# A change to a kernel

A Trainium2 kernel in raw Bass. Each change is traced through the code before it is run; then its result is given, and at the end why.

## The inputs

From the reference program:

~~~python
kernel_name = 'mk_macaron_d2_jaxref_r4_a1a2ec'
~~~

The reference program's inputs, by name, type and shape:

~~~text
L0_attn_x: float32 [8, 512, 256]
L0_attn_Wv: float32 [256, 256]
L0_attn_Wk: float32 [256, 256]
L0_attn_bk: float32 [256]
L0_attn_Wq: float32 [256, 256]
L0_attn_bq: float32 [256]
L0_attn_Wo: float32 [256, 256]
L0_ffn_w_gate: float32 [704, 256]
L0_ffn_w_up: float32 [704, 256]
L0_ffn_w_down: float32 [256, 704]
L1_attn_wq: float32 [256, 256]
L1_attn_aq: float32 [16, 256]
L1_attn_bq: float32 [256, 16]
L1_attn_wk: float32 [256, 256]
L1_attn_ak: float32 [16, 256]
L1_attn_bk: float32 [256, 16]
L1_attn_wv: float32 [256, 256]
L1_attn_av: float32 [16, 256]
L1_attn_bv: float32 [256, 16]
L1_attn_wo: float32 [256, 256]
L1_attn_ao: float32 [16, 256]
L1_attn_bo: float32 [256, 16]
L1_ffn_gamma_x: float32 [256]
L1_ffn_gamma_slot: float32 [256]
L1_ffn_slot_embeds: float32 [8, 128, 256]
L1_ffn_w1: float32 [256, 1024]
L1_ffn_w2: float32 [1024, 256]
~~~

## The kernel

This version passes the check below. Parts that the changes do not touch are left out, as marked.

~~~python
from contextlib import ExitStack
import numpy as np
import concourse.bass as bass
from concourse import mybir
B, T, D, P = 8, 512, 256, 128
NT = T // P
F, FC = 704, 6
FH = F // 2
NS, HID = 1024, 1024
NH, HD = 16, 16
DECAY = 0.99
BETA = DECAY ** P
C_ID, C_ROW, C_MASK, C_VB, C_NEG = 0, 128, 256, 384, 385
C_ALL = 513
DEBUG = []
LAB = ['']
def shape_constants():
    i = np.arange(P, dtype=np.float64)
    c = np.zeros((P, C_ALL), np.float64)
    c[:, C_ID:C_ID + P] = np.eye(P)
    c[:, C_ROW:C_ROW + P] = DECAY ** i[None, :]
    c[:, C_MASK:C_MASK + P] = np.where(i[:, None] <= i[None, :], DECAY ** (-i[:, None]), 0.0)
    c[:, C_VB] = DECAY * DECAY ** (P - 1 - i)
    c[:, C_NEG:C_NEG + P] = np.where(i[None, :] <= i[:, None], 0.0, -1e30)
    return c.astype(np.float32)
class Node:
    __slots__ = ("en", "fn", "deps", "sem", "by", "value", "cost", "end", "lab", "start")
    def __init__(self, en, fn, deps, sem, by, value=None):
        self.en, self.fn, self.deps, self.sem, self.by, self.value = en, fn, deps, sem, by, value
        self.lab = LAB[0]
class Cost:
    def __init__(self, en):
        self.en = en
    def each(self, out, rate):
        n = 1
        for d in out.shape[1:]:
            n *= d
        return n * rate
    def matmul(self, out, l, r, **kw):
        return self.each(out, 1.72 if l.dtype == mybir.dt.float32 else 0.43) + 3
    def transpose(self, out, src, ident):
        return 58
    def activation(self, out, *args, **kw):
        return 230 + self.each(out, 0.84)
    def vec(self, out, rate=1.05):
        if self.en == "pool":
            return 120 + self.each(out, 3.0)
        return 80 + self.each(out, rate)
    def tensor_copy(self, out, *args):
        return self.vec(out)
    def tensor_tensor(self, *args):
        return self.vec(args[0])
    def tensor_scalar(self, out, *args):
        return self.vec(out, 0.55)
    def scalar_tensor_tensor(self, out, *args):
        return self.vec(out)
    def tensor_reduce(self, out, src, *args, **kw):
        return self.vec(src)
    def reciprocal(self, out, *args):
        return self.vec(out)
    def bn_stats(self, out, src):
        return self.vec(src)
    def bn_aggr(self, out, src):
        return self.vec(src)
    def memset(self, out, *args):
        return self.vec(out)
    def dma_start(self, *args, **kw):
        return 600
ENGINES = ("pe", "act", "dve", "pool", "sp")
class Program:
    def __init__(self, nc, ctx):
        self.nc, self.ctx = nc, ctx
        self.sem = {n: ctx.enter_context(nc.semaphore("s_" + n)) for n in ENGINES}
        self.chains = {}
        self.dma_count = {}
        self.chain = None
    def on(self, chain):
        self.chain = self.chains.setdefault(chain, {n: [] for n in ENGINES})
    def op(self, en, fn, *deps, sig=True):
        n = Node(en, fn, flat(deps), en if sig else None, 1)
        self.chain[en].append(n)
        return n
    def dma(self, sem, fn, *deps):
        if sem not in self.sem:
            self.sem[sem] = self.ctx.enter_context(self.nc.semaphore("d_" + sem))
            self.dma_count[sem] = 0
        self.dma_count[sem] += 16
        n = Node("sp", fn, flat(deps), sem, 16, self.dma_count[sem])
        self.chain["sp"].append(n)
        return n
    def mark(self):
        out = []
        for n in ("pe", "act", "dve", "pool"):
            if self.chain[n]:
                last = self.chain[n][-1]
                last.sem = last.sem or n
                out.append(last)
        return out
    def merge(self, names):
        cost = {n: Cost(n) for n in ENGINES}
        at = {(c, n): 0 for c in names for n in ENGINES}
        free = {n: 0.0 for n in ENGINES}
        self.queue = {n: [] for n in ENGINES}
        for c in names:
            for n in ENGINES:
                for x in self.chains[c][n]:
                    x.end = None
        left = sum(len(self.chains[c][n]) for c in names for n in ENGINES)
        while left:
            best = None
            for rank, c in enumerate(names):
                for n in ENGINES:
                    q, i = self.chains[c][n], at[c, n]
                    if i >= len(q):
                        continue
                    start = free[n]
                    for d in q[i].deps:
                        if d.end is None:
                            start = None
                            break
                        if d.end > start:
                            start = d.end
                    if start is not None and (best is None or (start, rank) < best[0]):
                        best = ((start, rank), c, n, q[i])
            (start, _), c, n, x = best
            t = x.fn(cost[n]) if x.fn else 0
            free[n] = start + t
            x.start, x.cost = start, t
            x.end = start + t + (2000 if n == "sp" else 180 if n == "pe" else 100)
            self.queue[n].append(x)
            at[c, n] += 1
            left -= 1
        for n in ENGINES:
            v = 0
            for x in self.queue[n]:
                if x.sem == n:
                    v += 1
                    x.value = v
        return max(free.values())
    def play(self, en, eng):
        seen = {}
        for x in self.queue[en]:
# ... lines 143 to 149 left out
            if x.fn is not None:
                ins = x.fn(eng)
                if x.sem:
                    ins.then_inc(self.sem[x.sem], x.by)
def flat(x):
    if x is None:
        return []
    if isinstance(x, Node):
        return [x]
    return [t for y in x for t in flat(y)]
class Buf:
    def __init__(self, t):
        self.t = t
        self.rd = []
    def __getitem__(self, k):
        return self.t[k]
class Ring:
    def __init__(self, bufs):
        self.bufs, self.n = bufs, 0
    def take(self):
        b = self.bufs[self.n % len(self.bufs)]
        self.n += 1
        return b
def build(nc, a):
    f32, f32r, bf16, f16, u32 = (mybir.dt.float32, mybir.dt.float32r, mybir.dt.bfloat16,
                                 mybir.dt.float16, mybir.dt.uint32)
    ALU, ACT, AX = mybir.AluOpType, mybir.ActivationFunctionType, mybir.AxisListType.X
    ctx = ExitStack()
    with ctx:
        g = Program(nc, ctx)
        op, dma = g.op, g.dma
        def alloc(st, name, shape, dt):
            return Buf(st.enter_context(nc.sbuf_tensor(name, shape, dt)))
        def bc(ap, n):
            return ap.unsqueeze(len(ap.shape)).broadcast_to(list(ap.shape) + [n])
        cst = alloc(ctx, "cst", [P, C_ALL], f32)
        idb = alloc(ctx, "idb", [P, 2, P], bf16)
# ... lines 187 to 191 left out
        ident = cst[:, C_ID:C_ID + P]
        psum = ctx.enter_context(nc.psum_tensor("psum", [P, 8, 512], f32))
        def banks(lo, n, k):
            out = []
            for i in range(lo, lo + n, k):
                b = Buf(psum)
                b.i, b.k = i, k
                out.append(b)
            return Ring(out)
        def free_after(ring, *toks):
            for b in ring.bufs:
                b.rd = [[y.rd for y in z.bufs] if isinstance(z, Ring) else z for z in toks]
            return ring
        def pv(b):
            return psum[:, b.i:b.i + b.k, :].rearrange("p a n -> p (a n)")
        def layout_F0(st):
            return {"wgu": [alloc(st, f"wgu{s}", [P, 2, 2 * F], f32r) for s in "hl"],
                    "wd": [alloc(st, f"wd{s}", [P, FC, D], f32r) for s in "hl"]}
        def layout_F0_work(st, c, w):
            r = dict(w)
            r["xh"] = alloc(st, f"f0xh{c}", [P, 2, D], f32)
            r["xT"] = [alloc(st, f"f0xT{s}{c}", [P, 2, 2 * P], f32r) for s in "hl"]
            r["h"] = alloc(st, f"f0h{c}", [P, FC * P], f32)
            r["Y"] = alloc(st, f"f0Y{c}", [P, F], f32)
            r["M"] = alloc(st, f"f0M{c}", [P, F], f32)
            r["hT"] = [alloc(st, f"f0hT{s}{c}", [P, FC * P], f32r) for s in "hl"]
            r["sc"] = alloc(st, f"f0sc{c}", [P, 2, F // 16], f32)
            return r
        def layout_A0(st):
# ... lines 221 to 231 left out
            r["vf"] = Ring([alloc(st, f"a0vf{i}", [P, 2, D], f32) for i in range(2)])
            r["v"] = Ring([[alloc(st, f"a0v{s}{i}", [P, 2, D], f32r) for s in "hl"] for i in range(2)])
            r["af"] = Ring([alloc(st, f"a0af{i}", [P, P], f32) for i in range(2)])
            r["a"] = Ring([[alloc(st, f"a0a{s}{i}", [P, P], f32r) for s in "hl"] for i in range(2)])
            r["S"] = alloc(st, "a0S", [P, 2, D], f32)
            r["Sr"] = Ring([[alloc(st, f"a0S{s}{i}", [P, 2, D], f32r) for s in "hl"] for i in range(2)])
            r["yT"] = [alloc(st, f"a0yT{s}", [P, 2, T], f32r) for s in "hl"]
            return r
        def layout_A1(st):
            r = {}
            for n in ("q", "k", "v", "o"):
                r["w" + n] = [alloc(st, f"a1w{n}{s}", [P, 2, D], f32r) for s in "hl"]
            r["xh"] = alloc(st, "a1xh", [P, NT, D], f32)
            r["xT"] = [alloc(st, f"a1xT{s}", [P, 2, T], f32r) for s in "hl"]
            r["st"] = Ring([[alloc(st, f"a1st{s}{i}", [P, T], f16) for s in "hl"] for i in range(2)])
            r["Q"] = alloc(st, "a1Q", [P, 8, T], f16)
            r["K"] = alloc(st, "a1K", [P, 8, T], f16)
            flatv = alloc(st, "a1V", [P, NT * NH * 49], bf16)
            r["V"] = Buf(flatv[:, :].rearrange("p (t h n) -> p t h n", t=NT, h=NH))
            r["vw"] = flatv[:, 0:3072].bitcast(f32).rearrange("p (a n) -> p a n", a=3)
            r["P"] = Ring([alloc(st, f"a1P{i}", [P, T], f32) for i in range(3)])
            r["PT"] = Ring([alloc(st, f"a1PT{i}", [P, 2, T], f16) for i in range(2)])
            r["nm"] = Ring([alloc(st, f"a1nm{i}", [P, 1], f32) for i in range(6)])
            r["ri"] = Ring([alloc(st, f"a1ri{i}", [P, 8], f32) for i in range(2)])
            return r
        def layout_F1(st):
            r = {}
            r["se"] = [alloc(st, f"f1se{s}", [P, 2, NS], f16) for s in "hl"]
            r["w1"] = [alloc(st, f"f1w1{s}", [P, 2, HID], f16) for s in "hl"]
            r["w2"] = [alloc(st, f"f1w2{s}", [P, 8, D], f16) for s in "hl"]
            r["gx"] = Buf(cst[:, C_ROW:C_ROW + D])
            r["xn"] = [alloc(st, f"f1xn{s}", [P, NT, D], f16) for s in "hl"]
            r["xT"] = [alloc(st, f"f1xT{s}", [P, 2, T], f16) for s in "hl"]
            r["L"] = alloc(st, "f1L", [P, NT, NS], f32)
            r["e1"] = Ring([[alloc(st, f"f1e{s}{i}", [P, NT, 2 * P], f16) for s in "hl"] for i in range(2)])
            r["eT"] = [alloc(st, f"f1eT{s}", [P, 8, T], f16) for s in "hl"]
            r["d"] = Ring([alloc(st, f"f1d{i}", [P, 2, 512], f32) for i in range(2)])
            r["sl"] = [alloc(st, f"f1sl{s}", [P, 2, NS], f16) for s in "hl"]
            r["slrd"] = [None] * 4
            r["g"] = Ring([alloc(st, f"f1g{i}", [P, 2, 2 * P], f32) for i in range(2)])
            r["hT"] = [alloc(st, f"f1hT{s}", [P, 8, 2 * P], f16) for s in "hl"]
            r["pr"] = [alloc(st, f"f1pr{s}", [P, 8, D], f16) for s in "hl"]
            r["ms"] = alloc(st, "f1ms", [P, NT], f32)
            r["s2"] = Ring([alloc(st, f"f1s2{i}", [P, 2, NT], f32) for i in range(2)])
            r["mn"] = alloc(st, "f1mn", [P, 8], f32)
            r["s1"] = alloc(st, "f1s1", [P, 2, 8], f32)
            return r
        st1, st2, st3 = ExitStack(), ExitStack(), ExitStack()
        w0 = layout_F0(st1)
        FA = layout_F0_work(st1, "A", w0)
        FCW = layout_F0_work(st2, "C", w0)
# ... lines 283 to 285 left out
        A1 = layout_A1(st3)
        F1 = layout_F1(st3)
        def mm(out, l, r, start, stop):
            return lambda e: e.matmul(out, l, r, start=start, stop=stop)
        def group(out, terms, *deps, more=None):
            tok = None
            for n, (l, r) in enumerate(terms):
                last = n == len(terms) - 1
                tok = op("pe", mm(out, l, r, n == 0, last and more is None), *(deps if n == 0 else ()),
                         sig=last and more is None)
            if more is not None:
                tok = op("pe", mm(*more, False, True))
            return tok
        def three(lh, ll, rh, rl):
            return [(lh, rh), (lh, rl), (ll, rh)]
        def tr(out, src, *deps, sig=False):
            n = src.shape[0]
            return op("pe", lambda e: e.transpose(out, src, ident[:n, :n]), *deps, sig=sig)
        def split(src, hi, lo, *deps, scale=None, hi_en="act"):
            h32 = hi.bitcast(f32) if hi.dtype == f32r else hi
            if scale is None:
                th = (op("act", lambda e: e.activation(hi, src, ACT.Copy), *deps) if hi_en == "act" else
                      op(hi_en, lambda e: e.tensor_copy(hi, src), *deps))
                tl = op("dve", lambda e: e.tensor_tensor(lo, src, h32, ALU.subtract), th, *deps)
            else:
                th = op("act", lambda e: e.activation(hi, src, ACT.Copy, scale=scale), *deps)
                tl = op("dve", lambda e: e.scalar_tensor_tensor(lo, src, scale, h32, ALU.mult, ALU.subtract), th, *deps)
            return [th, tl]
        g.on("B")
        t_cst = dma("cst", lambda e: e.dma_start(cst[:, :], a["consts"]))
        x_d = a["L0_attn_x"].rearrange("b (t p) d -> p b t d", p=P)
        o_d = a["out"].rearrange("b (t p) d -> p b t d", p=P)
        xt = []
        for b in range(B):
            t = dma(f"x{b}", lambda e, b=b: e.dma_start(x[:, b, :, :], x_d[:, b, :, :]))
            xt.append([t] * NT)
        t_pw = [op("pool", lambda e: e.memset(pw[:, 0:4], -0.5)), op("pool", lambda e: e.memset(pw[:, 4:8], 0.5))]
        t_id1 = op("dve", lambda e: e.tensor_copy(idb[:, 0, :], cst[:, C_ID:C_ID + P]), t_cst)
        t_id2 = op("dve", lambda e: e.tensor_copy(idb[:, 1, :], cst[:, C_NEG:C_NEG + P]), t_cst)
        for c in "ABCD":
            g.on(c)
            op("pe", None, t_cst, sig=False)
        def layernorm(ch, b, xh, rms=False, tiles=range(NT)):
            st, mv, ve, rs = ln_small[ch]
            n = len(tiles)
            t_mv = []
            for i, t in enumerate(tiles):
                t1 = op("dve", lambda e, t=t, i=i: e.bn_stats(st[:, i, :], x[:, b, t, :]), xt[b][t], st.rd)
                t_mv.append(op("dve", lambda e, i=i: e.bn_aggr(mv[:, i, :], st[:, i, :]), t1, mv.rd))
            t2 = op("dve", lambda e: e.tensor_scalar(ve[:, 0, 0:n], mv[:, 0:n, 1], 1e-5, None, ALU.add), t_mv, ve.rd)
            t3 = op("pool", lambda e: e.tensor_tensor(rs[:, 0, 0:n], ve[:, 0, 0:n], pw[:, 0:n], ALU.pow), t2, t_pw, rs.rd)
            if rms:
                t4 = op("pool", lambda e: e.tensor_tensor(rs[:, 1, :], mv[:, :, 1], pw[:, 4:8], ALU.pow), t_mv, rs.rd)
                t5 = op("dve", lambda e: e.scalar_tensor_tensor(ve[:, 1, :], rs[:, 1, :], 16.0, rs[:, 0, :], ALU.mult, ALU.mult), t3, t4)
                t6 = op("dve", lambda e: e.tensor_scalar(ve[:, 1, :], ve[:, 1, :], 1e-12, None, ALU.max), t5)
                t7 = op("dve", lambda e: e.reciprocal(ve[:, 1, :], ve[:, 1, :]), t6)
                t3 = op("dve", lambda e: e.scalar_tensor_tensor(rs[:, 2, :], ve[:, 1, :], 16.0, rs[:, 0, :], ALU.mult, ALU.mult), t7)
            r = 2 if rms else 0
            out = []
            for i, t in enumerate(tiles):
                out.append(op("dve", lambda e, t=t, i=i: e.tensor_scalar(
                    xh[:, i, :], x[:, b, t, :], mv[:, i, 0:1], rs[:, r, i:i + 1], ALU.subtract, ALU.mult), t3, t_mv, xh.rd))
            st.rd, mv.rd, ve.rd, rs.rd = [t_mv, t2], [out, t3], [out, t3], [out]
            return out
        TIE = 1.0 - 2.0 ** -22
        def quant(src, dst, nb, Y, M, sc, *deps, mul_en="dve", n=P):
            s3 = src.rearrange("p (n k) -> p n k", k=16)
            d3 = dst.rearrange("p (n k) -> p n k", k=16)
            W = nb * 16
# ... lines 355 to 369 left out
        def ffn0_weights(R, ps, stage):
# ... lines 371 to 403 left out
            w0["ready"].extend(flat(toks))
        def ffn0(R, ch, ps, b, tp):
            xh, xT, h, hT, Y, M, sc = (R[k] for k in ("xh", "xT", "h", "hT", "Y", "M", "sc"))
            wg, wd = R["wgu"], R["wd"]
# ... lines 408 to 460 left out
        def attn0_weights(R, stage):
            toks = []
            for key, nm in (("q", "L0_attn_Wq"), ("k", "L0_attn_Wk"), ("v", "L0_attn_Wv"), ("o", "L0_attn_Wo")):
                st = stage.take()
                raw = st[:, :, 0:D]
                tl = dma("w" + key, lambda e, nm=nm, raw=raw: e.dma_start(raw, a[nm].rearrange("(k p) n -> p k n", p=P)), st.rd)
                st.rd = split(raw, R["w" + key][0][:, :, :], R["w" + key][1][:, :, :], tl)
                toks.append(st.rd)
            for i, nm in enumerate(("L0_attn_bq", "L0_attn_bk")):
                toks.append(dma("a0b", lambda e, i=i, nm=nm: e.dma_start(
                    R["bias"][:, i, :], a[nm].rearrange("(k p) -> p k", p=P), allow_slow_non_contiguous=True)))
            R["ready"] = toks
        def transposed(xh, xT, ps, t_xh, *deps):
            bk = ps.take()
            v = pv(bk)
            for k in range(2):
                for t in range(NT):
                    t_x = tr(v[:, k * T + t * P:k * T + (t + 1) * P], xh[:, t, k * P:(k + 1) * P], t_xh, bk.rd,
                             sig=k == 1 and t == NT - 1)
            xh.rd = [t_x]
            bk.rd = split(v.rearrange("p (k n) -> p k n", k=2), xT[0][:, :, :], xT[1][:, :, :], t_x, xT[0].rd, *deps)
            return bk.rd
        def proj_terms(W, xT, ns, ts_):
            out = []
            for k in range(2):
                out += three(W[0][:, k, ns], W[1][:, k, ns], xT[0][:, k, ts_], xT[1][:, k, ts_])
            return out
        def tok_terms(xT, W, ts_):
            out = []
            for k in range(2):
                out += three(xT[0][:, k, ts_], xT[1][:, k, ts_], W[0][:, k, :], W[1][:, k, :])
            return out
        def attn0(R, ch, ps, b):
# ... lines 494 to 520 left out
            S = R["S"]
# ... lines 522 to 597 left out
        WS = 64.0
        def ffn1_weights(R, ps, before):
            toks = []
            Lb = R["L"]
# ... lines 602 to 765 left out
        def ffn1_mlp(R, ps, b, t_sl, t_e2, s2, t_f):
# ... lines 767 to 801 left out
            for tp in range(2):
                bk = ps.take()
                v = pv(bk)
                for i in range(2):
                    ts_ = slice((2 * tp + i) * P, (2 * tp + i + 1) * P)
                    terms = []
                    for j in range(8):
                        terms += three(eT[0][:, j, ts_], eT[1][:, j, ts_], pr[0][:, j, :], pr[1][:, j, :])
                    to = group(v[:, i * D:(i + 1) * D], terms, t_e2, t_pr, bk.rd)
                for i in range(2):
                    t = 2 * tp + i
                    xt[b][t] = op("dve", lambda q, t=t, i=i, v=v: q.scalar_tensor_tensor(
                        x[:, b, t, :], v[:, i * D:(i + 1) * D], s2[:, 1, t:t + 1], x[:, b, t, :], ALU.mult, ALU.add), to, t_f)
                bk.rd = xt[b][2 * tp:2 * tp + 2]
            s2.rd = [xt[b]]
            eT[0].rd = [to]
            pr[0].rd = [to]
        def attn1_weights(R, ps, before):
            toks = []
            vw = R["vw"]
            for n, key in enumerate("qkvo"):
                w = R["P"].bufs[n % 3]
                w2 = w[:, :].rearrange("p (k d) -> p k d", k=2)
                bt = R["xh"][:, n, 0:32].rearrange("p (k r) -> p k r", k=2)
                at_ = vw[0:16, n % 3, :]
                tl = [dma("a1w" + key, lambda e, w2=w2, key=key: e.dma_start(w2, a["L1_attn_w" + key].rearrange("(k p) d -> p k d", p=P)), before, w.rd),
                      dma("a1w" + key, lambda e, bt=bt, key=key: e.dma_start(bt, a["L1_attn_b" + key].rearrange("(k p) r -> p k r", p=P)), before),
                      dma("a1w" + key, lambda e, at_=at_, key=key: e.dma_start(at_[:, 0:D], a["L1_attn_a" + key]), before, w.rd)]
                bk = ps.take()
                v = pv(bk)
                tb = []
                for k in range(2):
                    tb.append(tr(v[0:16, k * P:(k + 1) * P], bt[:, k, :], tl, bk.rd, sig=True))
                t1 = op("act", lambda e, v=v, at_=at_: e.activation(at_[:, D:2 * D], v[0:16, 0:D], ACT.Copy, scale=1.0 / 16.0), tb, before, w.rd)
                bk.rd = [t1]
                bk = ps.take()
                v = pv(bk)
                for k in range(2):
                    ks = slice(k * P, (k + 1) * P)
                    o = v[:, k * D:(k + 1) * D]
                    for m in range(2):
                        om = o[:, m * P:(m + 1) * P]
                        t = group(om, [(w2[:, m, ks], ident), (at_[:, ks], at_[:, D + m * P:D + (m + 1) * P])], tl, t1, bk.rd)
                w.rd = [t]
                W = R["w" + key]
                src = v.rearrange("p (k n) -> p k n", k=2)
                bk.rd = split(src, W[0][:, :, :], W[1][:, :, :], t, before)
                toks.append(bk.rd)
            t1 = op("dve", lambda e: e.memset(R["V"][:, :, :, 48:49], 1.0), before, toks)
            toks.append(t1)
            R["ready"] = toks
            R["xh"].rd = [toks]
            for pb in R["P"].bufs:
                pb.rd = [toks]
        def attn1(R, ch, pss, b):
            rdy = R["ready"]
            sring, tring, cring = pss
            xT, Q, K, V = R["xT"], R["Q"], R["K"], R["V"]
            t_xh = layernorm(ch, b, R["xh"])
            t_xT = []
            for k in range(2):
                bk = sring.take()
                v = pv(bk)
                for t in range(NT):
                    tt = tr(v[:, t * P:(t + 1) * P], R["xh"][:, t, k * P:(k + 1) * P], t_xh, bk.rd, sig=t == NT - 1)
                bk.rd = split(v, xT[0][:, k, :], xT[1][:, k, :], tt, xT[0].rd, rdy)
                t_xT.append(bk.rd)
            R["xh"].rd = [tt]
            t_qk = {}
            for c in range(2):
                for key, dst, kinds in (("q", Q, (0, 1, 0)), ("k", K, (0, 0, 1))):
                    bk = sring.take()
                    v = pv(bk)
                    tg = group(v, proj_terms(R["w" + key], xT, slice(c * P, (c + 1) * P), slice(0, T)), t_xT, bk.rd)
                    st = R["st"].take()
                    bk.rd = ts_ = split(v, st[0][:, :], st[1][:, :], tg, st[0].rd, scale=0.25 if key == "q" else None)
                    toks = []
                    for odd in range(2):
                        for part, kind in enumerate(kinds):
                            for j in range(4):
                                r = 32 * j + 16 * odd
                                o = 64 * odd + 16 * part
                                toks.append(dma(f"qk{key}{c}", lambda e, dst=dst, o=o, r=r, j=j, st=st, kind=kind, c=c: e.dma_start(
                                    dst[o:o + 16, 4 * c + j, :], st[kind][r:r + 16, :]), ts_, dst.rd))
                    st[0].rd = [toks[-1]]
                    t_qk[key, c] = toks[-1]
            t_V = []
            for t in range(NT):
                bk = sring.take()
                v = pv(bk)[:, 0:D]
                tg = group(v, tok_terms(xT, R["wv"], slice(t * P, (t + 1) * P)), t_xT, bk.rd)
                vf = R["P"].take()
                f1 = vf[:, 0:D].rearrange("p (h d) -> p h d", d=HD)
                v3 = v.rearrange("p (h d) -> p h d", d=HD)
                o = [V[:, t, :, 16 * i:16 * i + 16] for i in range(3)]
                t1 = op("act", lambda e, o=o, v3=v3: e.activation(o[0], v3, ACT.Copy), tg, V.rd)
                t2 = op("dve", lambda e, o=o, v3=v3, f1=f1: e.tensor_tensor(f1, v3, o[0], ALU.subtract), t1, vf.rd)
                bk.rd = [t1, t2]
                t3 = op("pool", lambda e, o=o, f1=f1: e.tensor_copy(o[1], f1), t2, V.rd)
                t4 = op("dve", lambda e, o=o, f1=f1: e.tensor_tensor(o[2], f1, o[1], ALU.subtract), t3, V.rd)
                vf.rd = [t4, t3]
                t_V.append([t1, t3, t4])
                xT[0].rd = [tg]
            ctxb = R["xh"]
            t_ctx = [[] for _ in range(NT)]
            work = [(t, h) for t in range(NT) for h in range(NH)]
            S, PTs, state = {}, {}, {}
            def scores(i):
                t, h = work[i]
                W = (t + 1) * P
                bk = sring.take()
                v = pv(bk)[:, 0:W]
                o = 64 * (h % 2)
                rows = slice(o, o + 48)
                q, k = Q[rows, h // 2, t * P:(t + 1) * P], K[rows, h // 2, 0:W]
                op("pe", mm(v, q, k, True, False), t_qk["q", h // 8], t_qk["k", h // 8], bk.rd, sig=False)
                tg = op("pe", mm(v[:, t * P:W], idb[:, 0, :], idb[:, 1, :], False, True), t_id1, t_id2)
                state["qk"] = tg
                nm = R["nm"].take()
                tm = op("dve", lambda e, nm=nm, v=v: e.tensor_reduce(nm[:, :], v, AX, ALU.max, negate=True), tg, nm.rd)
                pb = R["P"].take()
                te = op("act", lambda e, nm=nm, v=v, pb=pb, W=W: e.activation(pb[:, 0:W], v, ACT.Exp, bias=nm[:, 0:1]), tm, pb.rd)
                nm.rd = [te]
                bk.rd = [te]
                S[i] = (pb, te)
            def turn(i):
                t, h = work[i]
                W = (t + 1) * P
                pb, te = S.pop(i)
                bk = tring.take()
                v = pv(bk)
                for kb in range(t + 1):
                    tt = tr(v[:, kb * P:(kb + 1) * P], pb[:, kb * P:(kb + 1) * P], te, bk.rd, sig=kb == t)
                pb.rd = [tt]
                pt = R["PT"].take()
                bk.rd = split(v[:, 0:W], pt[:, 0, 0:W], pt[:, 1, 0:W], tt, pt.rd)
                PTs[i] = (pt, bk.rd)
            def values(i):
                t, h = work[i]
                pt, tp = PTs.pop(i)
                if h % 8 == 0:
                    state["c"] = cring.take()
                bk = state["c"]
                o = pv(bk)[:, (h % 8) * 49:(h % 8 + 1) * 49]
                terms = []
                for kb in range(t + 1):
                    ks = slice(kb * P, (kb + 1) * P)
                    terms += [(pt[:, 0, ks], V[:, kb, h, :]), (pt[:, 1, ks], V[:, kb, h, :])]
                tg = group(o, terms, tp, t_V, bk.rd)
                pt.rd = [tg]
                V.rd = [tg]
                if h % 8 == 7:
                    v = pv(bk)[:, 0:8 * 49].rearrange("p (h n) -> p h n", n=49)
                    ri = R["ri"].take()
                    cv = ctxb[:, t, (h // 8) * P:(h // 8 + 1) * P].rearrange("p (h d) -> p h d", d=HD)
                    t1 = op("dve", lambda e, ri=ri, v=v: e.reciprocal(ri[:, :], v[:, :, 48]), tg, ri.rd)
                    t2 = op("dve", lambda e, cv=cv, v=v: e.tensor_reduce(
                        cv, v[:, :, 0:48].rearrange("p h (s d) -> p h d s", s=3), AX, ALU.add), tg, ctxb.rd)
                    t3 = op("dve", lambda e, cv=cv, ri=ri: e.tensor_tensor(cv, cv, bc(ri[:, :], HD), ALU.mult), t1, t2)
                    bk.rd = [t1, t2]
                    ri.rd = [t3]
                    t_ctx[t].append(t3)
            N = len(work)
            for i in range(N + 2):
                if i < N:
                    scores(i)
                if 1 <= i <= N:
                    turn(i - 1)
                if i >= 2:
                    values(i - 2)
            Q.rd = K.rd = [state["qk"]]
            t_cT = []
            for k in range(2):
                bk = sring.take()
                v = pv(bk)
                for t in range(NT):
                    tt = tr(v[:, t * P:(t + 1) * P], ctxb[:, t, k * P:(k + 1) * P], t_ctx, bk.rd, sig=t == NT - 1)
                bk.rd = split(v, xT[0][:, k, :], xT[1][:, k, :], tt, xT[0].rd)
                t_cT.append(bk.rd)
            ctxb.rd = [tt]
            for t in range(NT):
                bk = sring.take()
                v = pv(bk)[:, 0:D]
                tg = group(v, tok_terms(xT, R["wo"], slice(t * P, (t + 1) * P)), t_cT, bk.rd)
                xt[b][t] = op("dve", lambda e, t=t, v=v: e.tensor_tensor(x[:, b, t, :], v, x[:, b, t, :], ALU.add), tg)
                bk.rd = [xt[b][t]]
            xT[0].rd = [tg]
        w0["ready"] = []
        for c, R in (("A", FA), ("C", FCW)):
            g.on(c)
            R["hz"] = op("dve", lambda e, h=R["h"]: e.memset(h[:, F:FC * P], 0.0))
        psA, psC, psB = banks(0, 2, 1), banks(2, 2, 1), banks(4, 4, 2)
        st0 = Ring([Buf(A0["xh"][:, :, :].rearrange("p (a t) d -> p a (t d)", a=2)), Buf(A0["kf"].t)])
        g.on("A")
        LAB[0] = "f0w"
        ffn0_weights(FA, psA, st0)
        g.on("B")
        LAB[0] = "a0w"
        attn0_weights(A0, st0)
        A0["xh"].rd, A0["kf"].rd = st0.bufs[0].rd, st0.bufs[1].rd
        LAB[0] = "ffn0a"
        for b in range(B):
            for tp in range(2):
# ... lines 1005 to 1009 left out
        LAB[0] = "attn0"
        for b in range(B):
            attn0(A0, "B", psB, b)
        m_B = g.mark()
        psA = free_after(banks(0, 3, 1), psA, psC, m_C)
        ps1, ps2 = free_after(banks(3, 3, 1), m_B, m_C), free_after(banks(6, 2, 1), m_B)
        LAB[0] = "f1w"
        ffn1_weights(F1, ps1, [m_B, m_C])
        g.on("A")
        LAB[0] = "ffn0b"
# ... lines 1020 to 1022 left out
        m_A = g.mark()
        def ffn1(b, ps1, ps2):
            g.on("B")
            LAB[0] = "f1s"
            r = ffn1_slots(F1, ps1, b)
            g.on("D")
            LAB[0] = "f1m"
            ffn1_mlp(F1, ps2, b, *r)
        for b in range(B):
            ffn1(b, ps1, ps2)
        g.on("B")
        m_B = g.mark()
        g.on("A")
        LAB[0] = "a1w"
        attn1_weights(A1, psA, m_A)
        m_A = g.mark()
        LAB[0] = "attn1"
        psA = (free_after(banks(0, 2, 1), m_A), free_after(banks(2, 1, 1), m_A), free_after(banks(3, 1, 1), m_A, m_B))
        ps1 = free_after(banks(4, 2, 1), m_B)
        for b in range(B):
            g.on("A")
            LAB[0] = "attn1"
            attn1(A1, "A", psA, b)
            ffn1(b, ps1, ps2)
            g.on("out")
            dma("out", lambda e, b=b: e.dma_start(o_d[:, b, :, :], x[:, b, :, :]), xt[b])
        g.on("out")
        g.chain["sp"].append(Node("sp", None, [g.chain["sp"][-1]], None, 0))
        EST = g.merge(("D", "B", "A", "C", "out"))
        if DEBUG:
            DEBUG[0](g, EST)
        block = ctx.enter_context(nc.Block())
        @block.sync
        def _(e):
            g.play("sp", e)
        @block.gpsimd
        def _(e):
            g.play("pool", e)
        @block.scalar
        def _(e):
            g.play("act", e)
        @block.vector
        def _(e):
            g.play("dve", e)
        @block.tensor
        def _(e):
            g.play("pe", e)
        ctx.callback(st3.close)
def kernel(**inputs):
# ... lines 1072 to 1077 left out
    for name, v in host.items():
        arrays[f"in_{name}"] = v
        aps[name] = nc.dram_tensor(f"in_{name}", v.shape, mybir.dt.from_np(v.dtype), kind="ExternalInput").ap()
    aps["out"] = nc.dram_tensor("out_0", (B, T, D), mybir.dt.float32, kind="ExternalOutput").ap()
# ... lines 1082 to 1085 left out
~~~

## The check

Each version is built for the chip and then run in the instruction-level simulator with its race detector on. The run must end, and the outputs must be finite and agree with the reference within bounds. A version can fail by a data race, a semaphore race, a deadlock, NaN or inf, wrong values, a read of memory that it has not written, or a refusal by the build. The simulator fills memory that was never written with NaN and refuses most reads of bytes that still belong to an earlier tile.

## Change 1, to the kernel above

~~~diff
--- before.py
+++ after.py
@@ -8,7 +8,9 @@
 FH = F // 2
 NS, HID = 1024, 1024
 NH, HD = 16, 16
+HEADS = list(range(0, NH, 2)) + list(range(1, NH, 2))
 DECAY = 0.99
+MAXROW = 4096.0
 BETA = DECAY ** P
 C_ID, C_ROW, C_MASK, C_VB, C_NEG = 0, 128, 256, 384, 385
 C_ALL = 513
@@ -246,13 +248,15 @@
             r["st"] = Ring([[alloc(st, f"a1st{s}{i}", [P, T], f16) for s in "hl"] for i in range(2)])
             r["Q"] = alloc(st, "a1Q", [P, 8, T], f16)
             r["K"] = alloc(st, "a1K", [P, 8, T], f16)
-            flatv = alloc(st, "a1V", [P, NT * NH * 49], bf16)
-            r["V"] = Buf(flatv[:, :].rearrange("p (t h n) -> p t h n", t=NT, h=NH))
-            r["vw"] = flatv[:, 0:3072].bitcast(f32).rearrange("p (a n) -> p a n", a=3)
-            r["P"] = Ring([alloc(st, f"a1P{i}", [P, T], f32) for i in range(3)])
-            r["PT"] = Ring([alloc(st, f"a1PT{i}", [P, 2, T], f16) for i in range(2)])
-            r["nm"] = Ring([alloc(st, f"a1nm{i}", [P, 1], f32) for i in range(6)])
-            r["ri"] = Ring([alloc(st, f"a1ri{i}", [P, 8], f32) for i in range(2)])
+            r["V"] = alloc(st, "a1V", [P, NT, NH, HD + 1], f32)
+            r["PT"] = Ring([alloc(st, f"a1PT{i}", [P, T], f32) for i in range(3)])
+            r["nm"] = Ring([alloc(st, f"a1nm{i}", [P, NH], f32) for i in range(2)])
+            r["mh"] = alloc(st, "a1mh", [P, NH], f16)
+            r["mt"] = alloc(st, "a1mt", [P, 2, 2, 8], f32)
+            r["mr"] = Ring([alloc(st, f"a1mr{i}", [32, P], f16) for i in range(2)])
+            r["ri"] = alloc(st, "a1ri", [P, NH], f32)
+            r["c"] = alloc(st, "a1c", [P, D], f32)
+            r["cT"] = Ring([[alloc(st, f"a1cT{s}{i}", [P, 2, P], f32r) for s in "hl"] for i in range(2)])
             return r
         def layout_F1(st):
             r = {}
@@ -322,7 +326,7 @@
         t_pw = [op("pool", lambda e: e.memset(pw[:, 0:4], -0.5)), op("pool", lambda e: e.memset(pw[:, 4:8], 0.5))]
         t_id1 = op("dve", lambda e: e.tensor_copy(idb[:, 0, :], cst[:, C_ID:C_ID + P]), t_cst)
         t_id2 = op("dve", lambda e: e.tensor_copy(idb[:, 1, :], cst[:, C_NEG:C_NEG + P]), t_cst)
-        for c in "ABCD":
+        for c in "ABCDE":
             g.on(c)
             op("pe", None, t_cst, sig=False)
         def layernorm(ch, b, xh, rms=False, tiles=range(NT)):
@@ -818,49 +822,53 @@
             pr[0].rd = [to]
         def attn1_weights(R, ps, before):
             toks = []
-            vw = R["vw"]
+            ones = [op("dve", lambda e: e.memset(R["V"][:, :, :, HD:HD + 1], 1.0), before),
+                    op("dve", lambda e: e.memset(R["K"][32:64, :, :], MAXROW), before),
+                    op("dve", lambda e: e.memset(R["K"][96:128, :, :], MAXROW), before)]
+            vw = R["Q"][0:16, :, :].rearrange("p j n -> p (j n)").bitcast(f32).rearrange("p (i n) -> p i n", i=4)
             for n, key in enumerate("qkvo"):
-                w = R["P"].bufs[n % 3]
+                w = R["PT"].take()
                 w2 = w[:, :].rearrange("p (k d) -> p k d", k=2)
                 bt = R["xh"][:, n, 0:32].rearrange("p (k r) -> p k r", k=2)
-                at_ = vw[0:16, n % 3, :]
+                at_ = vw[:, n, :]
                 tl = [dma("a1w" + key, lambda e, w2=w2, key=key: e.dma_start(w2, a["L1_attn_w" + key].rearrange("(k p) d -> p k d", p=P)), before, w.rd),
                       dma("a1w" + key, lambda e, bt=bt, key=key: e.dma_start(bt, a["L1_attn_b" + key].rearrange("(k p) r -> p k r", p=P)), before),
-                      dma("a1w" + key, lambda e, at_=at_, key=key: e.dma_start(at_[:, 0:D], a["L1_attn_a" + key]), before, w.rd)]
+                      dma("a1w" + key, lambda e, at_=at_, key=key: e.dma_start(at_[:, 0:D], a["L1_attn_a" + key]), before)]
                 bk = ps.take()
                 v = pv(bk)
                 tb = []
                 for k in range(2):
                     tb.append(tr(v[0:16, k * P:(k + 1) * P], bt[:, k, :], tl, bk.rd, sig=True))
-                t1 = op("act", lambda e, v=v, at_=at_: e.activation(at_[:, D:2 * D], v[0:16, 0:D], ACT.Copy, scale=1.0 / 16.0), tb, before, w.rd)
+                t1 = op("act", lambda e, v=v, at_=at_: e.activation(at_[:, D:2 * D], v[0:16, 0:D], ACT.Copy, scale=1.0 / 16.0), tb, before)
                 bk.rd = [t1]
                 bk = ps.take()
                 v = pv(bk)
+                def cols(ap, key=key):
+                    return ap.rearrange("p (j o r) -> p o r j", j=4, o=2) if key in "qk" else ap
                 for k in range(2):
                     ks = slice(k * P, (k + 1) * P)
-                    o = v[:, k * D:(k + 1) * D]
                     for m in range(2):
-                        om = o[:, m * P:(m + 1) * P]
-                        t = group(om, [(w2[:, m, ks], ident), (at_[:, ks], at_[:, D + m * P:D + (m + 1) * P])], tl, t1, bk.rd)
+                        om = v[:, k * D + m * P:k * D + (m + 1) * P]
+                        if key in "qk":
+                            om = om.rearrange("p (o r j) -> p o r j", o=2, j=4)
+                        t = group(om, [(w2[:, m, ks], cols(ident)), (at_[:, ks], cols(at_[:, D + m * P:D + (m + 1) * P]))], tl, t1, bk.rd)
                 w.rd = [t]
                 W = R["w" + key]
-                src = v.rearrange("p (k n) -> p k n", k=2)
-                bk.rd = split(src, W[0][:, :, :], W[1][:, :, :], t, before)
+                bk.rd = split(v.rearrange("p (k n) -> p k n", k=2), W[0][:, :, :], W[1][:, :, :], t, before)
                 toks.append(bk.rd)
-            t1 = op("dve", lambda e: e.memset(R["V"][:, :, :, 48:49], 1.0), before, toks)
-            toks.append(t1)
-            R["ready"] = toks
+            R["ready"] = [toks, ones]
             R["xh"].rd = [toks]
-            for pb in R["P"].bufs:
+            R["Q"].rd = [toks]
+            R["K"].rd = [ones]
+            for pb in R["PT"].bufs:
                 pb.rd = [toks]
-        def attn1(R, ch, pss, b):
+        def attn1_scores(R, ch, ps, b):
             rdy = R["ready"]
-            sring, tring, cring = pss
             xT, Q, K, V = R["xT"], R["Q"], R["K"], R["V"]
             t_xh = layernorm(ch, b, R["xh"])
             t_xT = []
             for k in range(2):
-                bk = sring.take()
+                bk = ps.take()
                 v = pv(bk)
                 for t in range(NT):
                     tt = tr(v[:, t * P:(t + 1) * P], R["xh"][:, t, k * P:(k + 1) * P], t_xh, bk.rd, sig=t == NT - 1)
@@ -870,7 +878,7 @@
             t_qk = {}
             for c in range(2):
                 for key, dst, kinds in (("q", Q, (0, 1, 0)), ("k", K, (0, 0, 1))):
-                    bk = sring.take()
+                    bk = ps.take()
                     v = pv(bk)
                     tg = group(v, proj_terms(R["w" + key], xT, slice(c * P, (c + 1) * P), slice(0, T)), t_xT, bk.rd)
                     st = R["st"].take()
@@ -878,114 +886,126 @@
                     toks = []
                     for odd in range(2):
                         for part, kind in enumerate(kinds):
-                            for j in range(4):
-                                r = 32 * j + 16 * odd
-                                o = 64 * odd + 16 * part
-                                toks.append(dma(f"qk{key}{c}", lambda e, dst=dst, o=o, r=r, j=j, st=st, kind=kind, c=c: e.dma_start(
-                                    dst[o:o + 16, 4 * c + j, :], st[kind][r:r + 16, :]), ts_, dst.rd))
+                            o = 64 * odd + 16 * part
+                            src = st[kind][64 * odd:64 * odd + 64, :]
+                            toks.append(dma(f"qk{key}{c}", lambda e, dst=dst, o=o, src=src, c=c: e.dma_start(
+                                dst[o:o + 16, 4 * c:4 * c + 4, :], src), ts_, dst.rd))
                     st[0].rd = [toks[-1]]
                     t_qk[key, c] = toks[-1]
             t_V = []
             for t in range(NT):
-                bk = sring.take()
+                bk = ps.take()
                 v = pv(bk)[:, 0:D]
                 tg = group(v, tok_terms(xT, R["wv"], slice(t * P, (t + 1) * P)), t_xT, bk.rd)
-                vf = R["P"].take()
-                f1 = vf[:, 0:D].rearrange("p (h d) -> p h d", d=HD)
-                v3 = v.rearrange("p (h d) -> p h d", d=HD)
-                o = [V[:, t, :, 16 * i:16 * i + 16] for i in range(3)]
-                t1 = op("act", lambda e, o=o, v3=v3: e.activation(o[0], v3, ACT.Copy), tg, V.rd)
-                t2 = op("dve", lambda e, o=o, v3=v3, f1=f1: e.tensor_tensor(f1, v3, o[0], ALU.subtract), t1, vf.rd)
-                bk.rd = [t1, t2]
-                t3 = op("pool", lambda e, o=o, f1=f1: e.tensor_copy(o[1], f1), t2, V.rd)
-                t4 = op("dve", lambda e, o=o, f1=f1: e.tensor_tensor(o[2], f1, o[1], ALU.subtract), t3, V.rd)
-                vf.rd = [t4, t3]
-                t_V.append([t1, t3, t4])
-                xT[0].rd = [tg]
-            ctxb = R["xh"]
-            t_ctx = [[] for _ in range(NT)]
-            work = [(t, h) for t in range(NT) for h in range(NH)]
-            S, PTs, state = {}, {}, {}
-            def scores(i):
-                t, h = work[i]
+                t1 = op("act", lambda e, t=t, v=v: e.activation(
+                    V[:, t, :, 0:HD], v.rearrange("p (h d) -> p h d", d=HD), ACT.Copy), tg, V.rd)
+                bk.rd = [t1]
+                t_V.append(t1)
+            xT[0].rd = [tg]
+            t_mx = []
+            mh, mt = R["mh"], R["mt"]
+            for t in range(NT):
                 W = (t + 1) * P
-                bk = sring.take()
-                v = pv(bk)[:, 0:W]
-                o = 64 * (h % 2)
-                rows = slice(o, o + 48)
-                q, k = Q[rows, h // 2, t * P:(t + 1) * P], K[rows, h // 2, 0:W]
-                op("pe", mm(v, q, k, True, False), t_qk["q", h // 8], t_qk["k", h // 8], bk.rd, sig=False)
-                tg = op("pe", mm(v[:, t * P:W], idb[:, 0, :], idb[:, 1, :], False, True), t_id1, t_id2)
-                state["qk"] = tg
+                G = (4, 2, 1, 1)[t]
                 nm = R["nm"].take()
-                tm = op("dve", lambda e, nm=nm, v=v: e.tensor_reduce(nm[:, :], v, AX, ALU.max, negate=True), tg, nm.rd)
-                pb = R["P"].take()
-                te = op("act", lambda e, nm=nm, v=v, pb=pb, W=W: e.activation(pb[:, 0:W], v, ACT.Exp, bias=nm[:, 0:1]), tm, pb.rd)
-                nm.rd = [te]
-                bk.rd = [te]
-                S[i] = (pb, te)
-            def turn(i):
-                t, h = work[i]
+                t_m = []
+                for h0 in range(0, NH, G):
+                    bk = ps.take()
+                    v = pv(bk)
+                    n = min(G, NH - h0)
+                    for i in range(n):
+                        h = HEADS[h0 + i]
+                        rows = slice(64 * (h % 2), 64 * (h % 2) + 48)
+                        s = v[:, i * W:(i + 1) * W]
+                        q, k = Q[rows, h // 2, t * P:(t + 1) * P], K[rows, h // 2, 0:W]
+                        op("pe", mm(s, q, k, True, False), t_qk["q", h // 8], t_qk["k", h // 8], bk.rd, sig=False)
+                        tg = op("pe", mm(s[:, t * P:W], idb[:, 0, :], idb[:, 1, :], False, True), t_id1, t_id2, sig=i == n - 1)
+                    tm = op("dve", lambda e, nm=nm, v=v, n=n, W=W, h0=h0: e.tensor_reduce(
+                        nm[:, h0:h0 + n], v[:, 0:n * W].rearrange("p (i k) -> p i k", i=n), AX, ALU.max, negate=True), tg, nm.rd)
+                    bk.rd = [tm]
+                    t_m.append(tm)
+                t1 = op("dve", lambda e, nm=nm: e.tensor_scalar(mh[:, :], nm[:, :], 1.0 / MAXROW, None, ALU.mult), t_m, mh.rd)
+                by = lambda ap: ap.rearrange("p (o j) -> p o j", o=2)
+                t2 = op("dve", lambda e, by=by: e.tensor_copy(mt[:, :, 0, :], by(mh[:, :])), t1, mt.rd)
+                t3 = op("dve", lambda e, by=by, nm=nm: e.scalar_tensor_tensor(
+                    mt[:, :, 1, :], by(nm[:, :]), 1.0 / MAXROW, by(mh[:, :]), ALU.mult, ALU.subtract), t1, mt.rd)
+                mh.rd, nm.rd = [t2, t3], [t1, t3]
+                bk = ps.take()
+                v = pv(bk)
+                t4 = tr(v[0:32, 0:P], mt[:, :, :, :].rearrange("p o q j -> p (o q j)"), t2, t3, bk.rd, sig=True)
+                mt.rd = [t4]
+                mr = R["mr"].take()
+                t5 = op("act", lambda e, mr=mr, v=v: e.activation(mr[:, :], v[0:32, 0:P], ACT.Copy), t4, mr.rd)
+                bk.rd = [t5]
+                toks = []
+                for odd in range(2):
+                    for part in range(2):
+                        r, o = 8 * (2 * odd + part), 64 * odd + 48 + part
+                        toks.append(dma(f"mx{t}", lambda e, o=o, r=r, t=t, mr=mr: e.dma_start(
+                            Q[o:o + 1, :, t * P:(t + 1) * P], mr[r:r + 8, :]), t5, Q.rd))
+                mr.rd = [toks[-1]]
+                t_mx.append(toks[-1])
+            return t_qk, t_mx, t_V, tg
+        def attn1_values(R, ps, cring, b, t_qk, t_mx, t_V, t_s):
+            Q, K, V = R["Q"], R["K"], R["V"]
+            for t in range(NT):
                 W = (t + 1) * P
-                pb, te = S.pop(i)
-                bk = tring.take()
+                G = (4, 2, 1, 1)[t]
+                cb = cring.take()
+                cv = pv(cb)[:, 0:NH * (HD + 1)].rearrange("p (h n) -> p h n", h=NH)
+                qs = slice(t * P, (t + 1) * P)
+                groups = [HEADS[h0:h0 + G] for h0 in range(0, NH, G)]
+                held = {}
+                def probs(hs, t=t, W=W, qs=qs):
+                    bk = ps.take()
+                    v = pv(bk)
+                    for i, h in enumerate(hs):
+                        rows = slice(64 * (h % 2), 64 * (h % 2) + 50)
+                        for kb in range(t + 1):
+                            s = v[:, i * W + kb * P:i * W + (kb + 1) * P]
+                            last = i == len(hs) - 1 and kb == t
+                            tg = op("pe", mm(s, K[rows, h // 2, kb * P:(kb + 1) * P], Q[rows, h // 2, qs], True, kb < t),
+                                    t_qk["q", h // 8], t_qk["k", h // 8], t_mx[t], bk.rd, sig=False)
+                            if kb == t:
+                                tg = op("pe", mm(s, idb[:, 1, :], idb[:, 0, :], False, True), t_id1, t_id2, sig=last)
+                    pt = R["PT"].take()
+                    te = op("act", lambda e, n=len(hs) * W: e.activation(pt[:, 0:n], v[:, 0:n], ACT.Exp), tg, pt.rd)
+                    bk.rd = [te]
+                    held[hs[0]] = (pt, te)
+                    return tg
+                def values(hs, t=t, W=W, cv=cv, cb=cb):
+                    pt, te = held.pop(hs[0])
+                    for i, h in enumerate(hs):
+                        terms = [(pt[:, i * W + kb * P:i * W + (kb + 1) * P], V[:, kb, h, :]) for kb in range(t + 1)]
+                        tg = group(cv[:, h, :], terms, te, t_V, cb.rd)
+                    pt.rd = [tg]
+                    return tg
+                for i in range(len(groups) + 1):
+                    if i < len(groups):
+                        t_p = probs(groups[i])
+                    if i > 0:
+                        tg = values(groups[i - 1])
+                ri, c = R["ri"], R["c"]
+                t1 = op("dve", lambda e, cv=cv: e.reciprocal(ri[:, :], cv[:, :, HD]), tg, ri.rd)
+                t2 = op("dve", lambda e, cv=cv: e.tensor_tensor(
+                    c[:, :].rearrange("p (h d) -> p h d", d=HD), cv[:, :, 0:HD], bc(ri[:, :], HD), ALU.mult), t1, c.rd)
+                cb.rd, ri.rd = [t1, t2], [t2]
+                bk = ps.take()
                 v = pv(bk)
-                for kb in range(t + 1):
-                    tt = tr(v[:, kb * P:(kb + 1) * P], pb[:, kb * P:(kb + 1) * P], te, bk.rd, sig=kb == t)
-                pb.rd = [tt]
-                pt = R["PT"].take()
-                bk.rd = split(v[:, 0:W], pt[:, 0, 0:W], pt[:, 1, 0:W], tt, pt.rd)
-                PTs[i] = (pt, bk.rd)
-            def values(i):
-                t, h = work[i]
-                pt, tp = PTs.pop(i)
-                if h % 8 == 0:
-                    state["c"] = cring.take()
-                bk = state["c"]
-                o = pv(bk)[:, (h % 8) * 49:(h % 8 + 1) * 49]
-                terms = []
-                for kb in range(t + 1):
-                    ks = slice(kb * P, (kb + 1) * P)
-                    terms += [(pt[:, 0, ks], V[:, kb, h, :]), (pt[:, 1, ks], V[:, kb, h, :])]
-                tg = group(o, terms, tp, t_V, bk.rd)
-                pt.rd = [tg]
-                V.rd = [tg]
-                if h % 8 == 7:
-                    v = pv(bk)[:, 0:8 * 49].rearrange("p (h n) -> p h n", n=49)
-                    ri = R["ri"].take()
-                    cv = ctxb[:, t, (h // 8) * P:(h // 8 + 1) * P].rearrange("p (h d) -> p h d", d=HD)
-                    t1 = op("dve", lambda e, ri=ri, v=v: e.reciprocal(ri[:, :], v[:, :, 48]), tg, ri.rd)
-                    t2 = op("dve", lambda e, cv=cv, v=v: e.tensor_reduce(
-                        cv, v[:, :, 0:48].rearrange("p h (s d) -> p h d s", s=3), AX, ALU.add), tg, ctxb.rd)
-                    t3 = op("dve", lambda e, cv=cv, ri=ri: e.tensor_tensor(cv, cv, bc(ri[:, :], HD), ALU.mult), t1, t2)
-                    bk.rd = [t1, t2]
-                    ri.rd = [t3]
-                    t_ctx[t].append(t3)
-            N = len(work)
-            for i in range(N + 2):
-                if i < N:
-                    scores(i)
-                if 1 <= i <= N:
-                    turn(i - 1)
-                if i >= 2:
-                    values(i - 2)
-            Q.rd = K.rd = [state["qk"]]
-            t_cT = []
-            for k in range(2):
-                bk = sring.take()
-                v = pv(bk)
-                for t in range(NT):
-                    tt = tr(v[:, t * P:(t + 1) * P], ctxb[:, t, k * P:(k + 1) * P], t_ctx, bk.rd, sig=t == NT - 1)
-                bk.rd = split(v, xT[0][:, k, :], xT[1][:, k, :], tt, xT[0].rd)
-                t_cT.append(bk.rd)
-            ctxb.rd = [tt]
-            for t in range(NT):
-                bk = sring.take()
+                for k in range(2):
+                    tt = tr(v[:, k * P:(k + 1) * P], c[:, k * P:(k + 1) * P], t2, bk.rd, sig=k == 1)
+                c.rd = [tt]
+                cT = R["cT"].take()
+                bk.rd = split(v[:, 0:D].rearrange("p (k n) -> p k n", k=2), cT[0][:, :, :], cT[1][:, :, :], tt, cT[0].rd)
+                t_cT = bk.rd
+                bk = ps.take()
                 v = pv(bk)[:, 0:D]
-                tg = group(v, tok_terms(xT, R["wo"], slice(t * P, (t + 1) * P)), t_cT, bk.rd)
-                xt[b][t] = op("dve", lambda e, t=t, v=v: e.tensor_tensor(x[:, b, t, :], v, x[:, b, t, :], ALU.add), tg)
+                to = group(v, tok_terms(cT, R["wo"], slice(0, P)), t_cT, bk.rd)
+                cT[0].rd = [to]
+                xt[b][t] = op("dve", lambda e, t=t, v=v: e.tensor_tensor(x[:, b, t, :], v, x[:, b, t, :], ALU.add), to)
                 bk.rd = [xt[b][t]]
-            xT[0].rd = [tg]
+            Q.rd = K.rd = [t_p, tg, t_s]
+            V.rd = [tg]
         w0["ready"] = []
         for c, R in (("A", FA), ("C", FCW)):
             g.on(c)
@@ -1037,18 +1057,23 @@
         attn1_weights(A1, psA, m_A)
         m_A = g.mark()
         LAB[0] = "attn1"
-        psA = (free_after(banks(0, 2, 1), m_A), free_after(banks(2, 1, 1), m_A), free_after(banks(3, 1, 1), m_A, m_B))
+        psA = free_after(banks(0, 1, 1), m_A)
+        psE = free_after(banks(1, 2, 1), m_A)
+        psV = free_after(banks(3, 1, 1), m_A, m_B)
         ps1 = free_after(banks(4, 2, 1), m_B)
         for b in range(B):
             g.on("A")
-            LAB[0] = "attn1"
-            attn1(A1, "A", psA, b)
+            LAB[0] = "a1s"
+            r = attn1_scores(A1, "A", psA, b)
+            g.on("E")
+            LAB[0] = "a1v"
+            attn1_values(A1, psE, psV, b, *r)
             ffn1(b, ps1, ps2)
             g.on("out")
             dma("out", lambda e, b=b: e.dma_start(o_d[:, b, :, :], x[:, b, :, :]), xt[b])
         g.on("out")
         g.chain["sp"].append(Node("sp", None, [g.chain["sp"][-1]], None, 0))
-        EST = g.merge(("D", "B", "A", "C", "out"))
+        EST = g.merge(("D", "B", "E", "A", "C", "out"))
         if DEBUG:
             DEBUG[0](g, EST)
         block = ctx.enter_context(nc.Block())
~~~

### Trace

1. Hunks in order.
- Constants `HEADS` (even heads, then odd) and `MAXROW = 4096.0`.
- `layout_A1`: `V` becomes f32 [P,4,16,17]; `PT` a ring of three f32 [P,512]; `nm` and `ri` change shape; new `mh`, `mt`, `mr`, `c`, `cT`; `P` and the old `vw` go.
- Chain "E" gets a PE start node.
- `attn1_weights`: memsets of `V` column 16 and `K[32:64]`, `K[96:128]`; `vw` aliases `Q[0:16]`; permuted columns for wq, wk.
- `attn1_scores`: Q/K relayout by one DMA per part on `qk{key}{c}`; a row-maximum pass; DMAs on `mx{t}` into Q rows 48, 49, 112, 113.
- `attn1_values`: transposed scores, Exp, values, output projection.
- Driver: `psA` bank 0, `psE` banks 1–2, `psV` bank 3; `merge` includes "E".

2. Space, bytes per partition. Old: V 6272, P 6144, PT 4096, nm 24, ri 64, total 16600. New: V 4352, PT 6144, nm 128, mh 32, mt 128, mr 512, ri 64, c 1024, cT 4096, total 16480. The layout shrinks by about 120 bytes.

3. `vw` over `Q`. 4096 f16 bitcast to 2048 f32 gives four slots of 512, one per key, so the removed `w.rd` waits on `at_` guarded a reuse that is gone. `w = R["PT"].take()` reuses slot 0 for key "o" and keeps `w.rd`. Can the first Q DMA overwrite `at_` too early? `R["Q"].rd = [toks]` holds the splits that follow every weight matmul; closed.

4. Permutation. `"p (j o r) -> p o r j"` sends source column 32j+16o+r to output column 64o+4r+j. Source column 32j+16o+r belongs to head 8c+2j+o, dimension r. The output `om` is contiguous, viewed with the same [2,16,4] shape; the moving operand has three free dims of element steps inside one partition. After projection `st` partition 64o+4r+j holds head 8c+2j+o, dimension r. The DMA reads 64 partitions by 512 and writes `dst[o:o + 16, 4 * c:4 * c + 4, :]`, 32768 elements on each side: source row 4r+j lands on partition r, slot 4c+j. For h=11: c=1, j=1, odd, slot 5 = 11//2. Both sides take partitions from dim 0. The values match; whether the builder wants equal shapes, the Trainium skill does not say.

5. K rows. The memsets fill 32–63 and 96–127; the DMAs then overwrite 32–47 and 96–111, waiting on `R["K"].rd = [ones]`. Rows 48, 49, 112, 113 keep 4096, exact in f16. The 50-row reads touch K rows 0–49 and 64–113, all written. Q rows 48–49 are written per tile by `mx{t}` before `t_mx[t]` is met.

6. DMA semaphores. Each `qk{key}{c}` carries 6 DMAs per batch: the wait is 96 for b=0, 768 for b=7. `mx{t}` carries 4: 64 up to 512. The Trainium skill page "DMA: Bandwidth & Descriptors" warns that a later DMA's increments can fill an earlier count. Batch b+1's DMAs wait on `Q.rd = K.rd = [t_p, tg, t_s]`, matmuls that follow the full counts of batch b. `st[0].rd` and `mr.rd` also use the full count. No partial wait arises.

7. Bank filling in the maximum pass. G·W is 512, 512, 384, 512 for t=0..3, within one bank. Head i starts and finishes its group before head i+1 sets `start`; cleared bits leave finished data in place. With `psA` a single bank, every take waits on `bk.rd`, the previous reader, and PE, DVE and ACT alternate on bank 0.

8. Row groups in the maximum pass. Even heads use partitions 0–47, odd heads 64–111. `HEADS` keeps each group of 4, 2 or 1 to one parity, and the switch at `h0 = 8` falls on a new take that waits on `tm`. Inside a bank remain the pairs of a 48-row matmul and the 128-row mask matmul, whose rows overlap. The Trainium skill page "TensorE: Matmul & The Clock Gate" states that matmuls start and end in program order, and ties concurrency to distinct row groups.

9. Maximum rows. `nm` is in `HEADS` order, so `by` gives (parity, slot). `mt` flattened is index 16o+8q+j; after the transpose row `r = 8 * (2 * odd + part)` matches. The DMA moves 8×128 elements into `Q[o:o + 1, :, t * P:(t + 1) * P]`, 1024 on each side. The product 4096·(hi+lo) returns about −max. A rounding error in it is common to every key of that query and cancels in the ratio; the f16 subnormal step times 4096 is about 2.4e-4, harmless for Exp. `mh.rd`, `mt.rd`, `nm.rd` cover reuse. The `mx{t}` write touches rows 48, 49, 112 and 113 only, disjoint from rows 0–47 and 64–111 being read, and columns of tile t only, disjoint from chain E's reads of earlier tiles.

10. `probs`. `s[k, q]` is K·Q over 50 rows. The mask `mm(s, idb[:, 1, :], idb[:, 0, :])` gives NEG[q, k], zero where k ≤ q: correct for the transposed form. For kb<t start and stop are both true; for kb=t the group stays open for the mask and no other start intervenes in that bank, since only chain E uses banks 1–2. The signalling `tg` is the last mask matmul. Exp of −1e30 gives 0, and the largest key gives about 1, so the denominator is nonzero. `pt` and `v` are locals of each call, so the lambda binds correctly.

11. Ring order in chain E. `ps` alternates banks 1, 2; `bk.rd` guards each reuse, set to `[te]` in `probs`. `PT` slot reuse at group i+3 waits on `pt.rd` set by `values` of group i, traced earlier. A parity switch inside `probs` also falls on a group boundary and so on the other bank.

12. `values`. 16×17 = 272 columns in bank 3; each head's group completes before the next start, all with 128 rows. Operands are f32 on both sides. `V` column 16: `t_V` follows `t_xT`, which waits on `rdy` containing `ones`. `t1`, `t2` read bank 3 on DVE after the last `tg`; `cb.rd = [t1, t2]` holds the next tile back. `t2` has one PSUM input. `cv[:, h, :]` is indexed by true head, so `c` matches the unpermuted wo.

13. Across batches. `V.rd = [tg]` delays the next ACT write of V. Dropped with the old block were `ctxb.rd` and the final `xT[0].rd`; in the batch loop `xh` and `xT` are now used only in `attn1_scores`, with `R["xh"].rd = [tt]` and `xT[0].rd = [tg]`. The write to `x` follows `layernorm`'s reads through the projection chain. Chain A at b+1 waits on E at b, and E at b only on A at b: no cycle. `play` and `ffn1_slots` are partly left out.

14. Weighing. No printed line yields a race, an unwritten read or a wrong index. The remaining risks are a build refusal of the DMAs with unequal shapes or of the permuted operands, and precision of the f32 value matmuls. The riskiest new access is the aliasing of `vw` on `Q`, closed by `R["Q"].rd = [toks]`, followed by the parity switch in bank 0, closed by `bk.rd = [tm]`. The forecast is a pass.

Verdict before the run: it passes the check (chance of passing: 66 in 100).

### Result

The version passed the check.

## Why change 1 passed

A near version failed with a data race:

~~~text
PsumBankConflict: PSUM bank conflict (core 0): PE WRITE(psum) and the earlier PE WRITE(psum) both use PSUM bank 0, partitions 0-31, and nothing orders them: the earlier instruction is PE instruction #10381 and engine PE is only synchronized with PE instructions through #10380. PSUM collision: two Tensor Engine matmuls from different row tiles (stationary operands at SBUF partitions 0 and 64, tiling mode 64x128) write the same PSUM bank quadrant (partitions 0-127 and 0-127) without ordering. The PE array runs different row tiles of one tiling mode concurrently; on trn2 this is NRT error 1004 (PSUM_COLLISION) at 4 or more fp32 columns per matmul and silently wrong sums at 1-2 columns.
[cut]
~~~

From that version to this one:

~~~diff
--- before.py
+++ after.py
@@ -9,4 +9,5 @@
 NS, HID = 1024, 1024
 NH, HD = 16, 16
+HEADS = list(range(0, NH, 2)) + list(range(1, NH, 2))
 DECAY = 0.99
 MAXROW = 4096.0
@@ -906,5 +907,5 @@
             for t in range(NT):
                 W = (t + 1) * P
-                G = T // W
+                G = (4, 2, 1, 1)[t]
                 nm = R["nm"].take()
                 t_m = []
@@ -914,5 +915,5 @@
                     n = min(G, NH - h0)
                     for i in range(n):
-                        h = h0 + i
+                        h = HEADS[h0 + i]
                         rows = slice(64 * (h % 2), 64 * (h % 2) + 48)
                         s = v[:, i * W:(i + 1) * W]
@@ -925,5 +926,5 @@
                     t_m.append(tm)
                 t1 = op("dve", lambda e, nm=nm: e.tensor_scalar(mh[:, :], nm[:, :], 1.0 / MAXROW, None, ALU.mult), t_m, mh.rd)
-                by = lambda ap: ap.rearrange("p (j o) -> p o j", o=2)
+                by = lambda ap: ap.rearrange("p (o j) -> p o j", o=2)
                 t2 = op("dve", lambda e, by=by: e.tensor_copy(mt[:, :, 0, :], by(mh[:, :])), t1, mt.rd)
                 t3 = op("dve", lambda e, by=by, nm=nm: e.scalar_tensor_tensor(
@@ -950,9 +951,9 @@
             for t in range(NT):
                 W = (t + 1) * P
-                G = T // W
+                G = (4, 2, 1, 1)[t]
                 cb = cring.take()
                 cv = pv(cb)[:, 0:NH * (HD + 1)].rearrange("p (h n) -> p h n", h=NH)
                 qs = slice(t * P, (t + 1) * P)
-                groups = [list(range(h0, min(h0 + G, NH))) for h0 in range(0, NH, G)]
+                groups = [HEADS[h0:h0 + G] for h0 in range(0, NH, G)]
                 held = {}
                 def probs(hs, t=t, W=W, qs=qs):
~~~

The weakest place is the packing of several heads' scores into one PSUM bank. Even heads read `Q` and `K` from partition 0, odd heads from partition 64: `rows = slice(64 * (h % 2), 64 * (h % 2) + 48)`. These are different row tiles. The rule comes from the Trainium skill page "PSUM — Partial Sum Buffer" and from the message, which agree: different row tiles of one tiling mode may not write one bank quadrant unsynchronised.

The near version took `h = h0 + i` and `list(range(h0, min(h0 + G, NH)))`, so at t=0 heads 0 to 3 alternated parity inside one bank, their matmuls carrying `sig=False` and no wait on each other. The message reports stationary operands at partitions 0 and 64 in bank 0. In this phase bank 0 is `psA`, so the pair likely lies in the maximum pass. The 128-row mask matmul between heads did not count as ordering.

Here `h = HEADS[h0 + i]` and `HEADS[h0:h0 + G]` keep each group to one parity, since G of 4, 2 or 1 divides 8. The parity switch falls on a new `ps.take()`, whose matmuls wait on `bk.rd = [tm]`, or `bk.rd = [te]` in `probs`. The kernel before the change took a bank per head and waited the same way. On the chip this version is not run.

The trace in hindsight. The forecast was right. Step 8 decided it, with step 11 for `probs`: one parity per group, and a wait on `tm` at the switch. Step 8's appeal to program order is weak support: the message shows that queue order does not protect matmuls of different row tiles, and the pairs left inside a bank hold because no two are different row tiles of one tiling mode: an odd head's matmul starts at partition 64 and its mask matmul at partition 0, but the mask matmul takes all 128 rows. The result settles the doubts of steps 4 and 14: the build accepted the DMAs with unequal shapes and the permuted operands, and the f32 value matmuls met the bounds in the simulator. Steps 3, 6, 7 and 11 to 13 assumed that the left-out lines of `play` turn dependencies into waits.

To carry over. When a change packs several matmul outputs into one PSUM bank, list the start partition and the tiling mode of each matmul's stationary operand: outputs from different row tiles of one tiling mode in one bank quadrant need separate banks or quadrants, one row tile, or a wait or an explicit drain between them, because TensorE program order is not enough.
